# A change to a kernel

A Trainium2 kernel in raw Bass for eight cores. Each change is traced through the code before it is run; then its result is given, and at the end why.

## The inputs

From the reference program:

~~~python
kernel_name = 'mk_flamingo_gated_d2_seqx_r8_7cd373'
~~~

The reference program's inputs, by name, type and shape, before any split over the cores:

~~~text
x: float32 [4, 256, 256]
ctx_512: float32 [4, 256, 64]
g_xattn: float32 [2]
g_ffn: float32 [2]
L0_xattn_q_norm_w: float32 [256]
L0_xattn_k_norm_w: float32 [64]
L0_xattn_w_out: float32 [256, 256]
L0_ffn_w1: float32 [1024, 256]
L0_ffn_b1: float32 [1024]
L0_ffn_w2: float32 [256, 1024]
L0_ffn_b2: float32 [256]
L1_xattn_Wq: float32 [2048, 256]
L1_xattn_w_kc_q: float32 [16, 128, 192]
L1_xattn_w_kc_kv: float32 [16, 128, 64]
L1_xattn_W_qr: float32 [16, 192, 64]
L1_xattn_W_kr: float32 [16, 64, 64]
L1_xattn_Wo: float32 [256, 2048]
L1_ffn_router_w: float32 [64, 256]
L1_ffn_gate_up_proj: float32 [64, 128, 256]
L1_ffn_down_proj: float32 [64, 256, 64]
L1_ffn_shared_gate_w: float32 [64, 256]
L1_ffn_shared_up_w: float32 [64, 256]
L1_ffn_shared_down_w: float32 [256, 64]
L1_ffn_shared_expert_gate_w: float32 [1, 256]
~~~

## The kernel

This version passes the check below. Parts that the changes do not touch are left out, as marked.

~~~python
from contextlib import ExitStack
import numpy as np
import concourse.bass as bass
from concourse import mybir
ALU = mybir.AluOpType
ACT = mybir.ActivationFunctionType
AX = mybir.AxisListType
F32 = mybir.dt.float32
F32R = mybir.dt.float32r
BF16 = mybir.dt.bfloat16
P = 128
CORES = 8
SEQS, T, D = 4, 256, 256
HALVES = T // P
DC = 64
KD = D // P
KT = T // P
EPS = 1e-5
TINY = 1e-5
NEG = -1e30
ROUND = 12582912.0
QH, HD, GROUPS = 16, 16, 4
SETS = QH // GROUPS
STRIP = 2 * HD
HID = 1024
HK = HID // P
HALF = HID // 2
LH, LK, LQ, LR = 16, 128, 192, 64
HP = LH // 2
FCH = 2 * LQ // P
LHALF = LQ // 2
LCUT = P - LHALF
CW = DC + 1
FOLDW = (("wqr", FCH * P), ("wkr", P), ("wkckv", 2 * DC), ("wo", 2 * D))
QUERYW = (("wq", 2 * D), ("wkcq", 2 * LQ))
E, EI, TOPK = 64, 64, 8
QUAD = 4
QUADS = E // QUAD
QI = QUAD * EI
GW = KD * 2 * QI
QW = GW + 2 * D
RAW_QUADS, OWN_QUADS, FOLD_QUADS = 2, 4, 6
HI_SLOTS = 9
AHEAD = 5
CHUNK = GW // 4
RW = E + 1
SHARED = (("router", KD * RW), ("gate_up", KD * 2 * EI), ("down", D))
PARAMS = (("g", 4), ("qw", D), ("kw", DC), ("b1", HID), ("b2", D))
PARAMS_EARLY = 4 + D + DC
CONSTS = (("cos0", HD), ("sin0", HD), ("cos0k", KT * HD), ("sin0k", KT * HD), ("ident", P), ("causal", T),
          ("cosk", KT * DC), ("sink", KT * DC), ("cosq", FCH * P), ("sinq", FCH * P))
CONSTS_ROPE = 2 * HD + 2 * KT * HD
CONSTS_EARLY = CONSTS_ROPE + P + T
def offsets(table):
    at, out = 0, {}
    for name, w in table:
        out[name] = (at, w)
        at += w
    return out, at
def pair_order(a):
    lo, hi = (a[:, n * LHALF:(n + 1) * LHALF].reshape((LQ,) + a.shape[2:]) for n in range(2))
    return np.stack([lo[:P], hi[:P], np.concatenate([lo[P:], hi[P:]])])
def shape_constants(half):
    f32 = np.float32
    tabs, width = offsets(CONSTS)
    c = np.zeros((P, width), f32)
    def put(name, a):
        at, w = tabs[name]
        c[:, at:at + w] = np.asarray(a, f32).reshape(P, w)
    t = np.arange(T, dtype=f32)
    mine = slice(half * P, (half + 1) * P)
    def angles(dim):
        inv = (f32(1.0) / f32(10000.0) ** (np.arange(0, dim, 2, dtype=f32) / f32(dim))).astype(f32)
        return (t[:, None] * inv[None, :]).astype(f32)
    def by_tile(a):
        return a.reshape(KT, P, -1).transpose(1, 0, 2)
    def signed(s):
        h = s.shape[-1] // 2
        return np.concatenate([-s[:, :h], s[:, h:]], -1)
    put("ident", np.eye(P))
    put("causal", np.where(t[None, :] <= t[mine, None], 0.0, NEG))
    a0 = np.concatenate([angles(HD)] * 2, -1)
    scale = f32(HD ** -0.5)
    put("cos0", np.cos(a0)[mine] * scale)
    put("sin0", signed(np.sin(a0))[mine] * scale)
    put("cos0k", by_tile(np.cos(a0)))
    put("sin0k", by_tile(signed(np.sin(a0))))
    ak = np.repeat(angles(DC), 2, -1)
    put("cosk", by_tile(np.cos(ak)))
    put("sink", by_tile(signed(np.sin(ak))))
    aq = np.repeat(angles(LQ), 2, -1)[mine]
    cos, sin = np.cos(aq), np.sin(aq)
    cross = np.concatenate([sin[:, LHALF:], -sin[:, :LHALF]], -1)
    for name, a in (("cosq", cos), ("sinq", cross)):
        put(name, pair_order(np.stack([a.T, a.T])).transpose(1, 0, 2))
    return c
LAG = {"heads": 0, "queries": 0, "reduced": 1, "scores": 2, "turned": 3, "values": 4, "context": 5, "output": 6}
C_STEPS = HP + max(LAG.values())
PE_ORDER = (("heads", "turned", "context", "scores", "values", "queries", "output", "reduced"),
            ("heads", "turned", "context", "scores", "queries", "reduced", "values", "output"),
            ("turned", "scores", "reduced", "values", "output", "context"),
            ("scores", "turned", "context", "output", "values"),
            ("turned", "output", "values", "context"),
            ("values", "output", "context"),
            ("context", "output"))
ACT_ORDER = (("heads", "turned", "context", "scores", "reduced"),
             ("heads", "turned", "context", "scores", "reduced"),
             ("turned", "reduced", "scores", "context"))
DVE_ORDER = (("turned", "scores", "values", "queries"),
             ("turned", "scores", "queries", "values"),
             ("scores", "turned", "values"))
SPLIT_STEPS = (*range(0, 6), *range(HP + 1, HP + 5))
SPLIT_AT = {q - 1: q for q in range(AHEAD, QUADS)}
FOLD_KINDS = ("keys", "output")
FOLDS = HP * len(FOLD_KINDS)
FOLDED = {"set 1": 1, "set 2": 2, "set 3": 3, "set 4": 4, "norm": 8, "h1": 11, "turned": 12, "y": 16}
POINTS = list(FOLDED)
FOLD_BANK = (7, 7, 7, 3, 7, 4, 5, 3, 7, 6, 3, 1, 7, 6, 3, 1)
FOLD_BY_DVE = (7, 8, 9, 13, 15)
WARM = {"start": 24, "scores": 4, "attn": 3, "norm": 1, "gelu": 4, "y": 5, "router": 10}
def folds_before(point):
    n = POINTS.index(point)
    return FOLDED[POINTS[n - 1]] if n else 0
def folds_by(dve, end):
    return sum((n in FOLD_BY_DVE) == dve for n in range(end))
def last_fold_in(bank, end=FOLDS):
    return max((n for n in range(end) if FOLD_BANK[n] == bank), default=None)
def at_step(i, stage):
    p = i - LAG[stage]
    return (p,) if 0 <= p < HP else ()
def in_order(orders, i):
    stages = orders[min(max(i - (HP - 2), 0), len(orders) - 1)]
    return [(stage, p) for stage in stages for p in at_step(i, stage)]
def context_bank(p):
    return 4 if p == HP - 1 else 6
def values_bank(p):
    return 2 if p in (HP - 3, HP - 1) else 7
class OwnSteps:
    def __init__(self, eng, sem):
        self.eng, self.sem, self.n = eng, sem, 0
    def __call__(self, ins):
        self.n += 1
        ins.then_inc(self.sem, 1)
        self.eng.wait_ge(self.sem, self.n)
def flamingo_core(nc, x, ctx, consts, params, wout, w1, w2, fold_w, query_w, shared, experts, out):
    tabs, CONSTW = offsets(CONSTS)
    pars, PARW = offsets(PARAMS)
    fws, FW = offsets(FOLDW)
    qws, QRW = offsets(QUERYW)
    shas, SHW = offsets(SHARED)
    with ExitStack() as stack:
        def sb(name, shape, dt=F32):
            return stack.enter_context(nc.sbuf_tensor(name, shape, dt))
        def sem(name):
            return stack.enter_context(nc.semaphore(name))
        pair_bank = [stack.enter_context(nc.psum_tensor(f"pair_bank{i}", [P, 2, 512], F32)) for i in range(4)]
        bank = [pair_bank[i // 2][:, i % 2, :] for i in range(8)]
        with ExitStack() as room:
            def rsb(name, shape, dt=F32):
                return room.enter_context(nc.sbuf_tensor(name, shape, dt))
            w_raw, ternary = rsb("w_raw", [P, 2, KD * HID]), rsb("ternary", [P, 2 * KD * HID], BF16)
            fold_raw, query_raw = rsb("fold_raw", [P, HP * FW]), rsb("query_raw", [P, HP * QRW])
            own_quads = rsb("own_quads", [P, OWN_QUADS * QW])
            qk, mout = rsb("qk", [P, HP, FCH * P]), rsb("mout", [P, HP, D])
        w_low, w_high = sb("w_low", [P, RAW_QUADS * QW], F32R), sb("w_high", [P, 3 * KD * HID - RAW_QUADS * QW], F32R)
        fold_low, query_low = sb("fold_low", [P, HP * FW], F32R), sb("query_low", [P, HP * QRW], F32R)
        own_low = sb("own_low", [P, OWN_QUADS * QW], F32R)
        qk_high, mout_high = sb("qk_high", [P, HP * FCH * P], F32R), sb("mout_high", [P, HP * D], F32R)
        x_sb, ctx_sb = sb("x_sb", [P, D]), sb("ctx_sb", [P, KT, DC])
        c_sb, par = sb("c_sb", [P, CONSTW]), sb("par", [P, PARW])
        tg = sb("tg", [P, 4])
        stats, mv = sb("stats", [P, 6]), sb("mv", [P, 2])
        var_eps, rstd = sb("var_eps", [P, 1]), sb("rstd", [P, 1])
        xn = sb("xn", [P, D])
        filler = sb("filler", [P, 2 * T], BF16)
        ones = sb("ones", [P, P])
        table_warm = sb("table_warm", [P, 8])
        def const(name):
            at, w = tabs[name]
            return c_sb[:, at:at + w]
        def param(name):
            at, w = pars[name]
            return par[:, at:at + w]
        ident = const("ident")
        probs_all = sb("probs_all", [P, 4, 2 * T])
        probs = [probs_all[:, s].rearrange("p (j t) -> p j t", j=2) for s in range(4)]
        probsT_all = sb("probsT_all", [P, 4, 2, KT, P])
        probsT = [probsT_all[:, s] for s in range(4)]
        set_probs = [probs_all[:, 2 * n:2 * n + 2].rearrange("p s (j t) -> p (s j) t", t=T) for n in range(2)]
        set_probsT = [probsT_all[:, 2 * n:2 * n + 2].rearrange("p s j k t -> p (s j) k t") for n in range(2)]
        negmax = sb("negmax", [P, QH])
        w1q = ternary[:, 0:KD * HID].rearrange("p (k n) -> p k n", k=KD)
        w2q = ternary[:, KD * HID:].rearrange("p (k n) -> p k n", k=HK)
        w_abs = sb("w_abs", [P, 4])
        w_mean, w_scale = sb("w_mean", [P, 2]), sb("w_scale", [P, 2])
        unround = sb("unround", [P, 1])
        w2_gain, b2_gain = sb("w2_gain", [P, 1]), sb("b2_gain", [P, D])
        kvtmp = sb("kvtmp", [P, KT, DC])
        kv_r = sb("kv_r", [P, KT, 2 * DC + 1])
        keys_c = sb("keys_c", [P, T])
        sh_sb = sb("sh_sb", [P, SHW])
        def lat(p, name):
            room, table, width = (fold_raw, fws, FW) if name in fws else (query_raw, qws, QRW)
            at, w = table[name]
            return room[:, p * width + at:p * width + at + w]
        quad_rooms = ((own_quads[:], own_low[:], OWN_QUADS), (w_raw[:].rearrange("p n w -> p (n w)"), w_low[:], RAW_QUADS),
                      (fold_raw[:], fold_low[:], FOLD_QUADS), (query_raw[:], query_low[:], QUADS))
        def quad_place(q, part):
            for *room, count in quad_rooms:
                if q < count:
                    return room[part][:, q * QW:(q + 1) * QW]
                q -= count
        def quad(q):
            return quad_place(q, 0)
        def quad_lo(q):
            return quad_place(q, 1)
        def sha(name):
            at, w = shas[name]
            return sh_sb[:, at:at + w]
        with ExitStack() as room:
            def rsb(name, shape, dt=F32):
                return room.enter_context(nc.sbuf_tensor(name, shape, dt))
            ksq, kn, kr, ktmp = (rsb(n, [P, KT, DC]) for n in ("ksq", "kn", "kr", "ktmp"))
            rkr, rk = rsb("rkr", [P, 1 + KT]), rsb("rk", [P, 1 + KT])
            qrot, qtmp = rsb("qrot", [P, QH, HD]), rsb("qtmp", [P, QH, HD])
            q_strips, qT = rsb("q_strips", [P, SETS, GROUPS, STRIP]), rsb("qT", [P, SETS, P])
            k_strips, keysT = rsb("k_strips", [P, KT, GROUPS, STRIP]), rsb("keysT", [P, T])
            masked = [rsb(f"masked{n}", [P, GROUPS, T]) for n in range(2)]
            v_strips, one_strips = rsb("v_strips", [P, KT, 2, GROUPS, STRIP]), rsb("one_strips", [P, 2, STRIP])
            psum_inv = rsb("psum_inv", [P, P])
            oT = rsb("oT", [P, KD, P])
            wout_sb = rsb("wout_sb", [P, KD, D])
        with ExitStack() as room:
            maxc, guard, step, ascale, adeq = (rsb(n, [P, 1]) for n in ("maxc", "guard", "step", "ascale", "adeq"))
            x_biased, a_rnd = rsb("x_biased", [P, D]), rsb("a_rnd", [P, D])
            aT = rsb("aT", [P, KD, P], BF16)
            pre, hid = rsb("pre", [P, 2, HALF]), rsb("hid", [P, 2, HALF])
            h_rnd = pre
            hmax2 = rsb("hmax2", [P, 2])
            hstep, hscale, hdeq = (rsb(n, [P, 1]) for n in ("hstep", "hscale", "hdeq"))
            hqT = rsb("hqT", [P, 2, HALF], BF16)
        with ExitStack() as room:
            hT = rsb("hT", [P, KD, P])
            q_heads = [rsb(f"q_heads{n}", [P, 2, P]) for n in range(2)]
            own_cos = [rsb(f"own_cos{n}", [P, FCH, P]) for n in range(2)]
            partner_sin = [rsb(f"partner_sin{n}", [P, FCH, P]) for n in range(2)]
            q_pair = [rsb(f"q_pair{n}", [P, P]) for n in range(2)]
            lneg = rsb("lneg", [P, LH])
            linv = [rsb(f"linv{n}", [P, 2]) for n in range(2)]
            ctx_c = [rsb(f"ctx_c{n}", [P, 2, DC]) for n in range(2)]
            ctxT = [rsb(f"ctxT{n}", [P, P]) for n in range(2)]
            rmax, tsum, tinv, sgate = (rsb(n, [P, 1]) for n in ("rmax", "tsum", "tinv", "sgate"))
            rexp, chosen, comb = rsb("rexp", [P, E]), rsb("chosen", [P, E]), rsb("comb", [P, E])
            top8 = rsb("top8", [P, TOPK])
            silu = [rsb(f"silu{k}", [P, QI]) for k in range(2)]
            act_u = [rsb(f"act_u{k}", [P, QI]) for k in range(2)]
            act_w = [rsb(f"act_w{k}", [P, QI]) for k in range(2)]
            actT_shared = rsb("actT_shared", [EI, P])
            actT = [rsb(f"actT{k}", [P, 2, P]) for k in range(2)]
            hT_hi, hT_lo = (rsb(f"hT_{part}", [P, KD, P], F32R) for part in ("hi", "lo"))
            hi_first = rsb("hi_first", [P, GW], F32R)
        hi_slots = [hi_first[:], *(room[:, n * GW:(n + 1) * GW] for room, count in ((w_high, 3), (qk_high, 3), (mout_high, 2))
                                   for n in range(count))]
        def quad_hi(q):
            return hi_slots[q % HI_SLOTS]
        def split_chunks(q):
            return 4 * min(q + 1, AHEAD)
        def split_low(eng, q, lo, hi):
            return eng.tensor_tensor(quad_lo(q)[:, lo:hi], quad(q)[:, lo:hi], quad_hi(q).bitcast(F32)[:, lo:hi],
                                     ALU.subtract)
        def across(a, n):
            return a.unsqueeze(1).broadcast_to([P, n, a.shape[-1]])
        x_in, ctx_in, rope_in, c_in, par_in, c2_in, par2_in = (
            sem(n) for n in ("x_in", "ctx_in", "rope_in", "c_in", "par_in", "c2_in", "par2_in"))
        w1_in, w2_in, wout_in, sh_in, stored = (sem(n) for n in ("w1_in", "w2_in", "wout_in", "sh_in", "stored"))
        fold_in, query_in = ([sem(f"{n}_in{p}") for p in range(HP)] for n in ("fold", "query"))
        e_in = [sem(f"e_in{q}") for q in range(QUADS)]
        dve_own, pool_own, act_own = sem("dve_own"), sem("pool_own"), sem("act_own")
        ones_ready, tg_ready = sem("ones_ready"), sem("tg_ready")
        k_var, k_root, a_var, a_root, strips_zero, v_ready = (
            sem(n) for n in ("k_var", "k_root", "a_var", "a_root", "strips_zero", "v_ready"))
        kr_ready, q_ready, kT_ready, keysT_sb, qT_ready, qT_sb_dve, qT_sb_act = (
            sem(n) for n in ("kr_ready", "q_ready", "kT_ready", "keysT_sb", "qT_ready", "qT_sb_dve", "qT_sb_act"))
        scores_ready, negmax_ready, exp_done, pT_ready, pT_sb_dve, pT_sb_act, sums_ready, pv_done = (
            sem(n) for n in ("scores_ready", "negmax_ready", "exp_done", "pT_ready", "pT_sb_dve", "pT_sb_act", "sums_ready",
                             "pv_done"))
        oT_sb, wout_done, x1_done = (sem(n) for n in ("oT_sb", "wout_done", "x1_done"))
        w_abs_act, w_abs_dve, w_sum_ready, w_scale_ready, w_rounded, unround_ready, wq_ready, x_biased_ready = (
            sem(n) for n in ("w_abs_act", "w_abs_dve", "w_sum_ready", "w_scale_ready", "w_rounded", "unround_ready", "wq_ready",
                             "x_biased_ready"))
        b_var, b_root, a_rnd_ready, aT_ready, aT_sb = (
            sem(n) for n in ("b_var", "b_root", "a_rnd_ready", "aT_ready", "aT_sb"))
        h1_ready, pre_ready, gelu_done, h_rnd_ready, hT_turned, hqT_dve, hqT_act, y_ready, x2_done = (
            sem(n) for n in ("h1_ready", "pre_ready", "gelu_done", "h_rnd_ready", "hT_turned", "hqT_dve", "hqT_act",
                             "y_ready", "x2_done"))
        kv_ready, kvT_ready, keys_c_sb = (sem(n) for n in ("kv_ready", "kvT_ready", "keys_c_sb"))
        folded, fold_act, fold_dve = sem("folded"), sem("fold_act"), sem("fold_dve")
        c_var, c_root, xc_ready, hT_ready, hT_sb = (sem(n) for n in ("c_var", "c_root", "xc_ready", "hT_ready", "hT_sb"))
        heads_ready, heads_sb, lq_ready, lq_turned, roped, last_roped, qr_ready, q_pair_sb = (
            sem(n) for n in ("heads_ready", "heads_sb", "lq_ready", "lq_turned", "roped", "last_roped", "qr_ready", "q_pair_sb"))
# ... lines 301 to 394 left out
            def low_of_half(n):
                g.wait_ge(e_hi_ready, n + 1)
                for c in range(2 * (n % 2), 2 * (n % 2) + 2):
                    split_low(nc.gpsimd, n // 2, c * CHUNK, (c + 1) * CHUNK).then_inc(e_lo_pool, 1)
# ... lines 399 to 407 left out
        def root(act, var_ready, root_ready):
            act.wait_ge(var_ready, 1)
            nc.scalar.activation(rstd[:], var_eps[:], ACT.Sqrt).then_inc(root_ready, 1)
        warmed = []
        def warm(func):
            n = len(warmed)
            warmed.append(func)
            nc.scalar.activation(table_warm[:, n:n + 1], ones[:, 0:1], func)
        def evacuated(s):
            return s // 2 + 1
        def nums_place(c):
            return bank[6][:, 0:P]
        def sums_place(c):
            return bank[6][:, P:2 * P] if c == 0 else bank[0][:, 0:P]
        def fold_home(n):
            p, kind = n // len(FOLD_KINDS), FOLD_KINDS[n % len(FOLD_KINDS)]
            home = {"keys": qk, "output": mout}[kind][:, p]
            return home, bank[FOLD_BANK[n]][:, 0:home.shape[-1]]
        def folds_at(point, dve):
            return [n for n in range(folds_before(point), FOLDED[point]) if (n in FOLD_BY_DVE) == dve]
        @block.scalar
        def _(act):
# ... lines 430 to 432 left out
            act.wait_ge(ones_ready, 2)
            warm(ACT.Sqrt)
            act.wait_ge(k_var, 1)
            nc.scalar.activation(rk[:, 1:], rkr[:, 1:], ACT.Sqrt).then_inc(k_root, 1)
            act.wait_ge(a_var, 1)
            nc.scalar.activation(rk[:, 0:1], rkr[:, 0:1], ACT.Sqrt).then_inc(a_root, 1)
            act.wait_ge(par_in, 16)
            nc.scalar.activation(tg[:], param("g"), ACT.Tanh).then_inc(tg_ready, 1)
            def copy_folds(point):
                for n in folds_at(point, False):
                    act.wait_ge(folded, n + 1)
                    home, src = fold_home(n)
                    nc.scalar.copy(home, src).then_inc(fold_act, 1)
            act.wait_ge(kT_ready, 1)
            nc.scalar.copy(keysT[:], bank[4][:, 0:T]).then_inc(keysT_sb, 1)
            act.wait_ge(qT_ready, 2)
            nc.scalar.copy(qT[:, 2:4].rearrange("p s t -> p (s t)"), bank[6][:, 0:2 * P]).then_inc(qT_sb_act, 1)
            def exps(s):
                if s >= 2:
                    act.wait_ge(pT_ready, 2 * (s - 1))
                for g in range(GROUPS):
                    at = GROUPS * s + g
                    act.wait_ge(negmax_ready, at + 1)
                    nc.scalar.activation(set_probs[s % 2][:, g], masked[s % 2][:, g], ACT.Exp, bias=negmax[:, at:at + 1],
                                         scale=-1.0).then_inc(exp_done, 1)
            def evacuate_pT(s):
                act.wait_ge(pT_ready, 2 * s + 2)
                if s >= 2:
                    act.wait_ge(pv_done, s - 1)
                nc.scalar.copy(set_probsT[s % 2][:, 2:4].rearrange("p g k t -> p (g k t)"), bank[5]).then_inc(pT_sb_act, 1)
            def absolutes(n):
                act.wait_ge(w1_in, 16)
                spare = qk[:, HP // 2:].rearrange("p h c -> p (h c)")[:, 0:HID]
                if n > 0:
                    act.wait_ge(w_abs_act, n)
                nc.scalar.activation(spare, w_raw[:, 0, n * HID:(n + 1) * HID], ACT.Abs, accum_out=w_abs[:, n:n + 1]
                                     ).then_inc(w_abs_act, 1)
            for s in range(SETS + 1):
                if s < SETS:
                    exps(s)
                if s in (1, 2):
                    absolutes(s - 1)
                if s >= 1:
                    evacuate_pT(s - 1)
                if s >= 2:
                    copy_folds(f"set {s - 1}")
            def signs(n, rounded, lo, hi):
                act.wait_ge(w_rounded, rounded)
                return nc.scalar.activation(ternary[:, n * KD * HID + lo:n * KD * HID + hi], w_raw[:, n, lo:hi], ACT.Sign,
                                            bias=unround[:])
            act.wait_ge(unround_ready, 1)
            signs(0, 1, 0, HID)
            signs(0, 2, HID, KD * HID).then_inc(wq_ready, 1)
            warm(ACT.Sqrt)
            copy_folds("set 4")
            act.wait_ge(b_var, 1)
            nc.scalar.activation(guard[:], var_eps[:], ACT.Sqrt, scale=(TINY / 127.0) ** 2)
            root(act, b_var, b_root)
            copy_folds("norm")
            warm(ACT.Gelu)
            for n in range(2):
                act.wait_ge(pre_ready, n + 1)
                nc.scalar.activation(hid[:, n], pre[:, n], ACT.Gelu).then_inc(gelu_done, 1)
            signs(1, KD + 1, 0, KD * HID).then_inc(wq_ready, 1)
            act.wait_ge(hT_turned, 2)
            nc.scalar.activation(hqT[:, 1], bank[5], ACT.Copy, bias=-ROUND).then_inc(hqT_act, 1)
            warm(ACT.Sqrt)
            copy_folds("h1")
            copy_folds("turned")
            act.wait_ge(kvT_ready, 1)
            nc.scalar.copy(keys_c[:], bank[5][:, 0:T]).then_inc(keys_c_sb, 1)
            root(act, c_var, c_root)
            copy_folds("y")
            warm(ACT.Exp)
            def exps_c(p):
                act.wait_ge(lneg_ready, p + 1)
                if p >= 4:
                    act.wait_ge(lpT_ready, p - 3)
                for j in range(2):
                    h = 2 * p + j
                    last = nc.scalar.activation(probs[p % 4][:, j], bank[j][:, 0:T], ACT.Exp, bias=lneg[:, h:h + 1])
                last.then_inc(lexp_done, 1)
            def evacuate_lpT(p):
                act.wait_ge(lpT_ready, p + 1)
                if p >= 4:
                    act.wait_ge(lpv_done, p - 3)
                nc.scalar.copy(probsT[p % 4].rearrange("p j k t -> p (j k t)"), bank[5]).then_inc(lpT_act, 1)
            def evacuate_heads(p):
                act.wait_ge(heads_ready, p + 1)
                if p >= 2:
                    act.wait_ge(lq_ready, p - 1)
                nc.scalar.copy(q_heads[p % 2][:].rearrange("p j t -> p (j t)"), bank[7][:, 2 * P:4 * P]
                               ).then_inc(heads_sb, 1)
            def evacuate_q(p):
                act.wait_ge(qr_ready, p + 1)
                if p >= 2:
                    act.wait_ge(ls_ready, p - 1)
                nc.scalar.copy(q_pair[p % 2][:], bank[6][:, 0:P]).then_inc(q_pair_sb, 1)
            def evacuate_ctx(p):
                act.wait_ge(ctxT_ready, p + 1)
                if p >= 2:
                    act.wait_ge(lout_done, p - 1)
                nc.scalar.copy(ctxT[p % 2][:], bank[context_bank(p)][:, P:2 * P]).then_inc(ctxT_sb, 1)
            def split_high(q, half):
                act.wait_ge(e_in[q], 16)
                if 4 <= q < 7:
                    act.wait_ge(qr_ready, HP)
                if 7 <= q < HI_SLOTS:
                    act.wait_ge(lout_done, HP)
                if q >= HI_SLOTS:
                    act.wait_ge(gate_ready, q - HI_SLOTS + 2)
                cols = slice(half * GW // 2, (half + 1) * GW // 2)
                nc.scalar.copy(quad_hi(q)[:, cols], quad(q)[:, cols]).then_inc(e_hi_ready, 1)
            stages_act = {"heads": evacuate_heads, "turned": evacuate_lpT, "context": evacuate_ctx, "scores": exps_c,
                          "reduced": evacuate_q}
            for i in range(C_STEPS):
                for stage, p in in_order(ACT_ORDER, i):
                    if stage != "turned" or p % 2 == 1:
                        stages_act[stage](p)
                for n, step_of_half in enumerate(SPLIT_STEPS):
                    if step_of_half == i:
                        split_high(*divmod(n, 2))
            warm(ACT.Sqrt)
            root(act, d_var, d_root)
            warm(ACT.Exp)
            act.wait_ge(hTd_sb, 1)
            nc.scalar.copy(hT_hi[:].rearrange("p k t -> p (k t)"), hT[:].rearrange("p k t -> p (k t)")).then_inc(hT_hi_ready, 1)
            act.wait_ge(rmax_ready, 1)
            nc.scalar.activation(rexp[:], bank[6][:, 0:E], ACT.Exp, bias=rmax[:, 0:1]).then_inc(rexp_done, 1)
            nc.scalar.activation(sgate[:], bank[6][:, E:RW], ACT.Exp, scale=-1.0).then_inc(sgate_done, 1)
            warm(ACT.Silu)
            def gates(n):
                act.wait_ge(gate_ready, n + 1)
                if n >= 2:
                    act.wait_ge(act_ready, n - 1)
                w = EI if n == 0 else QI
                nc.scalar.activation(silu[n % 2][:, 0:w], bank[n % 3][:, 0:w], ACT.Silu).then_inc(silu_done, 1)
            def evacuate_act(n):
                act.wait_ge(actT_ready, n + 1)
                src = bank[4 + n % 2]
                if n == 0:
                    nc.scalar.copy(actT_shared[:], src[0:EI, 0:P]).then_inc(actT_sb, 1)
                else:
                    if n >= 3:
                        act.wait_ge(down_done, n - 1)
                    nc.scalar.copy(actT[n % 2][:].rearrange("p c t -> p (c t)"), src[:, 0:2 * P]).then_inc(actT_sb, 1)
            for n in range(QUADS + 1):
                if n >= 2:
                    evacuate_act(n - 2)
                if n in SPLIT_AT:
                    split_high(SPLIT_AT[n], 0)
                gates(n)
                if n in SPLIT_AT:
                    split_high(SPLIT_AT[n], 1)
            for n in range(QUADS - 1, QUADS + 1):
                evacuate_act(n)
        @block.tensor
        def _(pe):
            def fold_keys(p, dst):
                for f in range(FCH):
                    last = nc.tensor.matmul(dst[:, f * P:(f + 1) * P], lat(p, "wqr")[:, f * P:(f + 1) * P],
                                            lat(p, "wkr"), start=True, stop=True)
                return last
            def fold_output(p, dst):
                wkckv = lat(p, "wkckv").rearrange("p (j d) -> p j d", j=2)
                wo = lat(p, "wo").rearrange("p (j d) -> p j d", j=2)
                for j in range(2):
                    last = nc.tensor.matmul(dst[j * DC:(j + 1) * DC], wkckv[:, j], wo[:, j], start=True, stop=True)
                return last
            def copied_out(b, end=FOLDS):
                n = last_fold_in(b, end)
                if n is not None:
                    copy_done(n)
            def copy_done(n):
                by_dve = n in FOLD_BY_DVE
                pe.wait_ge(fold_dve if by_dve else fold_act, folds_by(by_dve, n + 1))
            def folds(point):
                for n in range(folds_before(point), FOLDED[point]):
                    p, kind = n // len(FOLD_KINDS), FOLD_KINDS[n % len(FOLD_KINDS)]
                    pe.wait_ge(fold_in[p], 16)
                    if FOLD_BANK[n] == 3:
                        pe.wait_ge(negmax_ready, QH)
                    if FOLD_BANK[n] == 6:
                        pe.wait_ge(aT_sb, 1)
                    if FOLD_BANK[n] in (4, 5):
                        pe.wait_ge(pT_sb_dve, SETS)
                        pe.wait_ge(pT_sb_act, SETS)
                    if FOLD_BANK[n] == 1:
                        pe.wait_ge(pre_ready, 2)
                    copied_out(FOLD_BANK[n], n)
                    {"keys": fold_keys, "output": fold_output}[kind](p, fold_home(n)[1]).then_inc(folded, 1)
            def keep_clock(count, free_bank):
                for _ in range(count):
                    nc.tensor.matmul(free_bank, filler[:, 0:P], filler[:], start=True, stop=True)
            pe.wait_ge(ones_ready, 1)
            keep_clock(WARM["start"], bank[2])
            pe.wait_ge(c_in, 16)
            pe.wait_ge(kr_ready, 1)
            for i in range(KT):
                last = nc.tensor.transpose(bank[4][:, i * P:(i + 1) * P], k_strips[:, i].rearrange("p g d -> p (g d)"), ident)
            last.then_inc(kT_ready, 1)
            pe.wait_ge(q_ready, 1)
            for s in range(SETS):
                last = nc.tensor.transpose(bank[5 + s // 2][:, s % 2 * P:(s % 2 + 1) * P],
                                           q_strips[:, s].rearrange("p g d -> p (g d)"), ident)
                if s % 2 == 1:
                    last.then_inc(qT_ready, 1)
            strip = lambda g: slice(g * STRIP, (g + 1) * STRIP)
            def scores(s):
                if s == 0:
                    pe.wait_ge(keysT_sb, 1)
                    pe.wait_ge(qT_sb_dve, 1)
                else:
                    pe.wait_ge(negmax_ready, GROUPS * s)
                if s == 2:
                    pe.wait_ge(qT_sb_act, 1)
                for g in range(GROUPS):
                    last = nc.tensor.matmul(bank[g][:, 0:T], qT[strip(g), s], keysT[strip(g)], start=True, stop=True)
                last.then_inc(scores_ready, 1)
            def turn_probs(s, half):
                if s >= 1:
                    pe.wait_ge((pT_sb_dve, pT_sb_act)[half], s)
                dst = bank[4 + half].rearrange("p (j k t) -> p j k t", j=2, k=KT)
                for j in range(2):
                    g = 2 * half + j
                    pe.wait_ge(exp_done, GROUPS * s + g + 1)
                    for k in range(KT):
                        last = nc.tensor.transpose(dst[:, j, k], set_probs[s % 2][:, g, k * P:(k + 1) * P], ident)
                last.then_inc(pT_ready, 1)
            def values(s):
                c, n = divmod(s, 2)
                if s == 0:
                    pe.wait_ge(v_ready, 4)
                    pe.wait_ge(qT_sb_act, 1)
                if s == 2:
                    pe.wait_ge(negmax_ready, QH)
                    pe.wait_ge(oT_sb, 1)
                pe.wait_ge(pT_sb_dve, s + 1)
                pe.wait_ge(pT_sb_act, s + 1)
                for part in range(2):
                    for k in range(KT):
                        for g in range(GROUPS):
                            stationary = one_strips[:, n] if part == 0 else v_strips[:, k, n, g]
                            opens = n == 0 and k == 0 and (part == 0 or c == 1)
                            last = nc.tensor.matmul((sums_place, nums_place)[part](c)[strip(g)], stationary,
                                                    set_probsT[n][:, g, k], start=opens,
                                                    stop=(n == 1 and k == KT - 1), skip_group_check=True)
                    if part == 0 and n == 1:
                        last.then_inc(sums_ready, 1)
                last.then_inc(pv_done, 1)
            scores(0)
            keep_clock(WARM["scores"], bank[7])
            scores(1)
            def weight_sum(n):
                pe.wait_ge(ones_ready, 2)
                pe.wait_ge((w_abs_act, w_abs_dve)[n], 2)
                for half in range(2):
                    at = 2 * n + half
                    last = nc.tensor.matmul(bank[1 + n][:, 0:1], ones[:], w_abs[:, at:at + 1], start=(half == 0), stop=(half == 1))
                last.then_inc(w_sum_ready, 1)
            for s in range(SETS + 1):
                if s < SETS:
                    turn_probs(s, 0)
                    turn_probs(s, 1)
                if s == SETS - 1:
                    pe.wait_ge(negmax_ready, QH)
                    weight_sum(0)
                if s + 2 < SETS:
                    scores(s + 2)
                if s >= 1:
                    values(s - 1)
                    folds(f"set {s}")
            keep_clock(WARM["attn"], bank[1])
            pe.wait_ge(wout_in, 16)
            for k in range(KD):
                pe.wait_ge(oT_sb, k + 1)
                last = nc.tensor.matmul(bank[1][:, 0:D], oT[:, k], wout_sb[:, k], start=(k == 0), stop=(k == KD - 1))
            last.then_inc(wout_done, 1)
            weight_sum(1)
            folds("norm")
            pe.wait_ge(oT_sb, 2)
            keep_clock(WARM["norm"], bank[0])
            pe.wait_ge(a_rnd_ready, 1)
            for k in range(KD):
                last = nc.tensor.transpose(bank[6][:, k * P:(k + 1) * P], a_rnd[:, k * P:(k + 1) * P], ident)
            last.then_inc(aT_ready, 1)
            pe.wait_ge(aT_sb, 1)
            for n in range(2):
                if n == 0:
                    pe.wait_ge(wq_ready, 1)
                for k in range(KD):
                    last = nc.tensor.matmul(bank[n], aT[:, k], w1q[:, k, n * HALF:(n + 1) * HALF],
                                            start=(k == 0), stop=(k == KD - 1))
                last.then_inc(h1_ready, 1)
            folds("h1")
            keep_clock(WARM["gelu"], bank[2])
            for bank_next in (4, 5):
                copied_out(bank_next)
            for n in range(2):
                pe.wait_ge(h_rnd_ready, n + 1)
                for c in range(HK // 2):
                    last = nc.tensor.transpose(bank[4 + n][:, c * P:(c + 1) * P], h_rnd[:, n, c * P:(c + 1) * P], ident)
                last.then_inc(hT_turned, 1)
            folds("turned")
            pe.wait_ge(wq_ready, 2)
            pe.wait_ge(hqT_dve, 1)
            for c in range(HK):
                n, at = c // (HK // 2), c % (HK // 2) * P
                if c == HK // 2:
                    pe.wait_ge(hqT_act, 1)
                last = nc.tensor.matmul(bank[2][:, 0:D], hqT[:, n, at:at + P], w2q[:, c],
                                        start=(c == 0), stop=(c == HK - 1))
            last.then_inc(y_ready, 1)
            pe.wait_ge(kv_ready, 1)
            for i in range(KT):
                last = nc.tensor.transpose(bank[5][:, i * P:(i + 1) * P], kv_r[:, i, 0:2 * DC], ident)
            last.then_inc(kvT_ready, 1)
            folds("y")
            keep_clock(WARM["y"], bank[0])
            pe.wait_ge(xc_ready, 1)
            pe.wait_ge(hqT_dve, 1)
            for k in range(KD):
                last = nc.tensor.transpose(bank[4][:, k * P:(k + 1) * P], xn[:, k * P:(k + 1) * P], ident)
            last.then_inc(hT_ready, 1)
            def heads(p):
                pe.wait_ge(query_in[p], 16)
                if p == 0:
                    pe.wait_ge(hT_sb, 1)
                    copied_out(7)
                for before in at_step(p + LAG["heads"] - 1, "values"):
                    pe.wait_ge(ctx_ready, before + 1)
                wq = lat(p, "wq").rearrange("p (k j l) -> p k j l", k=KD, j=2)
                for j in range(2):
                    for dk in range(KD):
                        last = nc.tensor.matmul(bank[7][:, (2 + j) * P:(3 + j) * P], wq[:, dk, j], hT[:, dk],
                                                start=(dk == 0), stop=(dk == KD - 1))
                last.then_inc(heads_ready, 1)
            def queries(p):
                pe.wait_ge(heads_sb, p + 1)
                if p >= 1:
                    pe.wait_ge(lq_turned, p)
                w, q = lat(p, "wkcq"), q_heads[p % 2]
                at = 0
                for f, j, lo, hi in ((0, 0, 0, LHALF), (1, 0, 0, LHALF), (0, 1, LHALF, P), (1, 1, LHALF, P), (2, 1, 0, P)):
                    last = nc.tensor.matmul(bank[2][lo:hi, f * P:(f + 1) * P], w[:, at:at + hi - lo], q[:, j],
                                            start=True, stop=True)
                    at += hi - lo
                last.then_inc(lq_ready, 1)
            def reduced(p):
                if p < HP - 1:
                    pe.wait_ge(roped, p + 1)
                else:
                    pe.wait_ge(last_roped, 1)
                copy_done(len(FOLD_KINDS) * p)
                if p == 0:
                    copied_out(6)
                for before in at_step(p + LAG["reduced"], "context"):
                    pe.wait_ge(ctxT_sb, before + 1 if p < HP - 1 else before)
                if p >= 1:
                    pe.wait_ge(q_pair_sb, p)
                for f in range(FCH):
# ... lines 794 to 796 left out
            def scores_c(p):
                if p == 0:
                    copied_out(1)
                    pe.wait_ge(keys_c_sb, 1)
                pe.wait_ge(q_pair_sb, p + 1)
                if p >= 1:
                    pe.wait_ge(lexp_done, p)
                for j in range(2):
                    rows = slice(j * DC, (j + 1) * DC)
                    last = nc.tensor.matmul(bank[j][:, 0:T], q_pair[p % 2][rows], keys_c[rows], start=True, stop=True)
                last.then_inc(ls_ready, 1)
            def turn_probs_c(p):
                pe.wait_ge(lexp_done, p + 1)
                if p >= 2:
                    pe.wait_ge((lpT_dve, lpT_act)[p % 2], evacuated(p - 2))
                dst = bank[4 + p % 2].rearrange("p (j k t) -> p j k t", j=2, k=KT)
                for j in range(2):
                    for k in range(KT):
                        last = nc.tensor.transpose(dst[:, j, k], probs[p % 4][:, j, k * P:(k + 1) * P], ident)
                last.then_inc(lpT_ready, 1)
# ... lines 817 to 829 left out
            def turn_context(p):
                pe.wait_ge(ctx_ready, p + 1)
                pe.wait_ge(q_pair_sb, HP if p + LAG["context"] >= HP else p + LAG["context"] - LAG["reduced"])
                if 1 <= p < HP - 1:
                    pe.wait_ge(ctxT_sb, p)
                nc.tensor.transpose(bank[context_bank(p)][:, P:2 * P],
                                    ctx_c[p % 2][:].rearrange("p j d -> p (j d)"), ident).then_inc(ctxT_ready, 1)
            def output(p):
                pe.wait_ge(ctxT_sb, p + 1)
                copy_done(len(FOLD_KINDS) * p + 1)
                if p == 0:
                    copied_out(3)
                nc.tensor.matmul(bank[3][:, 0:D], ctxT[p % 2][:], mout[:, p], start=(p == 0), stop=(p == HP - 1)
                                 ).then_inc(lout_done, 1)
            stages = {"heads": heads, "queries": queries, "reduced": reduced, "scores": scores_c, "turned": turn_probs_c,
                      "values": values_c, "context": turn_context, "output": output}
            for i in range(C_STEPS):
                for stage, p in in_order(PE_ORDER, i):
                    stages[stage](p)
            keep_clock(WARM["router"], bank[0])
            pe.wait_ge(xd_ready, 1)
            for k in range(KD):
# ... lines 852 to 854 left out
            pe.wait_ge(hTd_sb, 1)
            router = sha("router").rearrange("p (k e) -> p k e", k=KD)
            for k in range(KD):
                last = nc.tensor.matmul(bank[6][:, 0:RW], hT[:, k], router[:, k], start=(k == 0), stop=(k == KD - 1))
            last.then_inc(logits_ready, 1)
            def gates_ups(n):
# ... lines 861 to 883 left out
            def turn_act(n):
                pe.wait_ge(act_ready, n + 1)
                dst = bank[4 + n % 2]
                if n == 0:
                    last = nc.tensor.transpose(dst[0:EI, 0:P], act_w[0][:, 0:EI], ident)
                else:
                    if n >= 2:
                        pe.wait_ge(actT_sb, n - 1)
                    for c in range(2):
                        last = nc.tensor.transpose(dst[:, c * P:(c + 1) * P], act_w[n % 2][:, c * P:(c + 1) * P], ident)
                last.then_inc(actT_ready, 1)
            def down(n):
                acc = bank[7][:, 0:D]
                pe.wait_ge(actT_sb, n + 1)
                if n == 0:
                    nc.tensor.matmul(acc, actT_shared[:], sha("down")[0:EI], start=True, stop=False).then_inc(down_done, 1)
                    return
                for c in range(2):
                    at = GW + c * D
                    last = nc.tensor.matmul(acc, actT[n % 2][:, c], quad(n - 1)[:, at:at + D], start=False,
                                            stop=(n == QUADS and c == 1))
                last.then_inc(down_done, 1)
# ... lines 906 to 914 left out
        def statistics(own, var_ready):
            own(nc.vector.bn_stats(stats[:], x_sb[:]))
            own(nc.vector.bn_aggr(mv[:], stats[:]))
            nc.vector.tensor_scalar(var_eps[:], mv[:, 1:2], EPS, None, ALU.add).then_inc(var_ready, 1)
        def normalised(own, dve, root_ready, done):
            dve.wait_ge(root_ready, 1)
            own(nc.vector.reciprocal(rstd[:], rstd[:]))
            nc.vector.tensor_scalar(xn[:], x_sb[:], mv[:, 0:1], rstd[:], ALU.subtract, ALU.mult).then_inc(done, 1)
        @block.vector
        def _(dve):
# ... lines 925 to 952 left out
            def maxima(s):
                dve.wait_ge(scores_ready, s + 1)
                if s == 0:
                    dve.wait_ge(c_in, 16)
                if s >= 2:
                    dve.wait_ge(exp_done, GROUPS * (s - 1))
                for g in range(GROUPS):
                    at = GROUPS * s + g
                    nc.vector.tensor_tensor_reduce(masked[s % 2][:, g], bank[g][:, 0:T], const("causal"), -1.0, -NEG,
                                                   ALU.add, ALU.min, accum_out=negmax[:, at:at + 1]).then_inc(negmax_ready, 1)
            def evacuate_pT(s):
                dve.wait_ge(pT_ready, 2 * s + 1)
                if s >= 2:
                    dve.wait_ge(pv_done, s - 1)
                nc.vector.tensor_copy(set_probsT[s % 2][:, 0:2].rearrange("p g k t -> p (g k t)"), bank[4]).then_inc(pT_sb_dve, 1)
            def normalise_sets(c):
                if c == 0:
                    dve.wait_ge(pv_done, 2)
                dve.wait_ge(sums_ready, c + 1)
                own(nc.vector.reciprocal(psum_inv[:], sums_place(c)))
                dve.wait_ge(pv_done, 2 * c + 2)
                nc.vector.tensor_tensor(oT[:, c], nums_place(c), psum_inv[:], ALU.mult).then_inc(oT_sb, 1)
            def copy_folds(point):
                for n in folds_at(point, True):
                    dve.wait_ge(folded, n + 1)
                    home, src = fold_home(n)
                    nc.vector.tensor_copy(home, src).then_inc(fold_dve, 1)
            def w2_absolutes(n):
                dve.wait_ge(w2_in, 16)
                nc.vector.tensor_reduce(w_abs[:, 2 + n:3 + n], w_raw[:, 1, n * HID:(n + 1) * HID], AX.X, ALU.add,
                                        apply_absolute_value=True).then_inc(w_abs_dve, 1)
            def weight_scale(n):
                dve.wait_ge(w_sum_ready, n + 1)
                own(nc.vector.tensor_scalar(w_mean[:, n:n + 1], bank[1 + n][:, 0:1], 1.0 / (D * HID), TINY, ALU.mult, ALU.max))
                nc.vector.reciprocal(w_scale[:, n:n + 1], w_mean[:, n:n + 1]).then_inc(w_scale_ready, 1)
# ... lines 988 to 1015 left out
            nc.vector.tensor_scalar(aT[:].rearrange("p k t -> p (k t)"), bank[6][:, 0:D], -ROUND, None, ALU.add
                                    ).then_inc(aT_sb, 1)
            copy_folds("norm")
            dve.wait_ge(par2_in, 16)
            for n in range(2):
# ... lines 1021 to 1035 left out
            nc.vector.tensor_scalar(hqT[:, 0], bank[4], -ROUND, None, ALU.add).then_inc(hqT_dve, 1)
            copy_folds("h1")
            copy_folds("turned")
            dve.wait_ge(y_ready, 1)
            dve.wait_ge(x_biased_ready, 1)
# ... lines 1041 to 1066 left out
            def maxima_c(p):
                dve.wait_ge(ls_ready, p + 1)
                nc.vector.tensor_reduce(lneg[:, 2 * p:2 * p + 2], pair_bank[0][:, :, 0:T],
                                        AX.X, ALU.max, negate=True).then_inc(lneg_ready, 1)
            def evacuate_lpT(p):
                dve.wait_ge(lpT_ready, p + 1)
                if p >= 4:
                    dve.wait_ge(lpv_done, p - 3)
                nc.vector.tensor_copy(probsT[p % 4].rearrange("p j k t -> p (j k t)"), bank[4]).then_inc(lpT_dve, 1)
            def normalise(p):
                dve.wait_ge(lpv_done, p + 1)
                if p >= 2:
                    dve.wait_ge(ctxT_ready, p - 1)
                both = bank[values_bank(p)][:, 0:2 * CW].rearrange("p (j d) -> p j d", d=CW)
                own(nc.vector.reciprocal(linv[p % 2][:], both[:, :, DC]))
                nc.vector.tensor_tensor(ctx_c[p % 2][:], both[:, :, 0:DC],
                                        linv[p % 2][:].unsqueeze(2).broadcast_to([P, 2, DC]), ALU.mult
                                        ).then_inc(ctx_ready, 1)
            stages_dve = {"turned": evacuate_lpT, "scores": maxima_c, "values": normalise, "queries": turn}
            for i in range(C_STEPS):
                for stage, p in in_order(DVE_ORDER, i):
                    if stage != "turned" or p % 2 == 0:
                        stages_dve[stage](p)
            dve.wait_ge(lout_done, HP)
# ... lines 1091 to 1132 left out
def laid_out(f):
    c = np.ascontiguousarray
    def rows(*vs):
        return c(np.broadcast_to(np.concatenate([v.reshape(-1) for v in vs])[None], (P, sum(v.size for v in vs))))
    def kmajor(w):
        return w.T.reshape(-1, P, w.shape[0]).transpose(1, 0, 2)
    def pairs_by_row(w, rows_axis):
        w = w.reshape((HP, 2) + w.shape[1:])
        return w.transpose(0, 2, 1, 3).reshape(HP, w.shape[2], -1)
    wqr = f["L1_xattn_W_qr"]
    both = np.zeros((HP, 2, LQ, P), wqr.dtype)
# ... lines 1144 to 1156 left out
    flat = lambda a: a.reshape(P, -1)
    router = np.concatenate([f["L1_ffn_router_w"], f["L1_ffn_shared_expert_gate_w"]], 0)
    gate_up = np.concatenate([f["L1_ffn_shared_gate_w"], f["L1_ffn_shared_up_w"]], 0)
    sdown = np.zeros((P, D), gate_up.dtype)
    sdown[:EI] = f["L1_ffn_shared_down_w"].T
    shared = np.concatenate([flat(kmajor(router)), flat(kmajor(gate_up)), sdown], 1)
    gu = f["L1_ffn_gate_up_proj"].reshape(QUADS, QUAD, 2, EI, KD, P).transpose(0, 5, 4, 2, 1, 3).reshape(QUADS, P, -1)
    dn = f["L1_ffn_down_proj"].transpose(0, 2, 1).reshape(QUADS, 2, P, D).transpose(0, 2, 1, 3).reshape(QUADS, P, -1)
# ... lines 1165 to 1174 left out
ARGS = ("x", "ctx", "consts", "params", "wout", "w1", "w2", "fold_w", "query_w", "shared", "experts")
def kernel(**inputs):
    import concourse.bacc as bacc
    from concourse.bass_utils import run_bass_kernel_spmd
    nc = bacc.Bacc("TRN2", target_bir_lowering=False, num_devices=CORES)
    per_core = laid_out({k: np.asarray(v) for k, v in inputs.items()})
    args = [nc.dram_tensor(k, per_core[0][k].shape, mybir.dt.from_np(per_core[0][k].dtype), kind="ExternalInput").ap()
            for k in ARGS]
    out = nc.dram_tensor("y", (P, D), F32, kind="ExternalOutput").ap()
    flamingo_core(nc, *args, out)
    r = run_bass_kernel_spmd(nc, per_core, core_ids=list(range(CORES)))
    return np.stack([r.results[core]["y"] for core in range(CORES)]).reshape(SEQS, T, D)
~~~

## The check

Each version is built for the chip and then run in the instruction-level simulator with its race detector on. The run must end, and the outputs must be finite and agree with the reference within bounds. A version can fail by a data race, a semaphore race, a deadlock, NaN or inf, wrong values, a read of memory that it has not written, or a refusal by the build. The simulator fills memory that was never written with NaN and refuses most reads of bytes that still belong to an earlier tile.

## Change 1, to the kernel above

~~~diff
--- before.py
+++ after.py
@@ -113,11 +113,11 @@
 SPLIT_AT = {q - 1: q for q in range(AHEAD, QUADS)}
 FOLD_KINDS = ("keys", "output")
 FOLDS = HP * len(FOLD_KINDS)
-FOLDED = {"set 1": 1, "set 2": 2, "set 3": 3, "set 4": 4, "norm": 8, "h1": 11, "turned": 12, "y": 16}
+FOLDED = {"set 1": 1, "set 2": 2, "set 3": 4, "set 4": 5, "norm": 9, "h1": 12, "turned": 13, "y": 16}
 POINTS = list(FOLDED)
-FOLD_BANK = (7, 7, 7, 3, 7, 4, 5, 3, 7, 6, 3, 1, 7, 6, 3, 1)
-FOLD_BY_DVE = (7, 8, 9, 13, 15)
-WARM = {"start": 24, "scores": 4, "attn": 3, "norm": 1, "gelu": 4, "y": 5, "router": 10}
+FOLD_BANK = (7, 7, 7, 3, 2, 7, 4, 5, 3, 7, 6, 3, 1, 7, 6, 3)
+FOLD_BY_DVE = (7, 8, 9, 10, 13, 15)
+WARM = {"start": 24, "scores": 4, "attn": 3, "norm": 1, "gelu": 4, "y": 1, "router": 10}
 def folds_before(point):
     n = POINTS.index(point)
     return FOLDED[POINTS[n - 1]] if n else 0
@@ -610,7 +610,7 @@
                 for n in range(folds_before(point), FOLDED[point]):
                     p, kind = n // len(FOLD_KINDS), FOLD_KINDS[n % len(FOLD_KINDS)]
                     pe.wait_ge(fold_in[p], 16)
-                    if FOLD_BANK[n] == 3:
+                    if FOLD_BANK[n] in (2, 3):
                         pe.wait_ge(negmax_ready, QH)
                     if FOLD_BANK[n] == 6:
                         pe.wait_ge(aT_sb, 1)
~~~

### Trace

1. The diff, hunk by hunk.
 - `FOLDED`: the cumulative ends become 1, 2, 4, 5, 9, 12, 13, 16.
 - `FOLD_BANK`: a 2 enters at index 4 and later entries shift by one; the last 1 drops off.
 - `FOLD_BY_DVE`: 10 joins; this touches the `fold_dve` and `fold_act` counts.
 - `WARM["y"]`: 5 becomes 1, fewer filler matmuls into bank 0.
 - `folds`: the `negmax_ready` wait now also covers bank 2.

2. The new schedule by (fold, bank) is:
 - set 1 (0,7); set 2 (1,7); set 3 (2,7), (3,3); set 4 (4,2)
 - norm (5,7), (6,4), (7,5), (8,3)
 - h1 (9,7), (10,6), (11,3)
 - turned (12,1)
 - y (13,7), (14,6), (15,3)

 There are sixteen banks for `FOLDS` = 16. DVE copies 7, 8, 9, 10, 13 and 15; ACT copies the other ten.

3. Fold 3, bank 3, at set 3. Could scores still be unread there? `pe.wait_ge(negmax_ready, QH)` stands at s = 3 before `weight_sum(0)` and again in `folds`, so all 16 DVE maxima are done. ACT copies folds 2 and 3 at s = 4 through `copy_folds("set 3")`. Closed.

4. Fold 4, bank 2, earlier users. They are the start filler, `scores(s)` with g = 2, and DVE's maxima. The widened `if FOLD_BANK[n] in (2, 3):` waits for 16, which closes this side. `copied_out(2, 4)` finds no earlier fold and adds no wait.

5. Fold 4, bank 2, later users. It is a keys fold with p = 2, so it writes `bank[2][:, 0:384]`. Its reader is ACT: `copy_folds("set 4")` stands after `act.wait_ge(unround_ready, 1)` and two `signs` calls, which wait for `w_rounded` 1 and 2. After the fold, PE issues `keep_clock(WARM["attn"], bank[1])`, the wout matmuls into bank 1, then `weight_sum(1)`. That last call writes `bank[1 + n][:, 0:1]`, which is `bank[2][:, 0:1]`, column 0 of fold 4's result. Is the write held until `nc.scalar.copy(home, src)` is done?

6. PE's waits between fold 4 and that write are `wout_in` 16, `oT_sb` 1 and 2, `ones_ready` 2, and `w_abs_dve` 2. None is `fold_act`. `wout_in` is a DMA, `ones_ready` is old, and ACT itself waits for `ones_ready` 2 at its start. `oT_sb` comes from `normalise_sets`, whose printed waits are `pv_done` and `sums_ready`, both PE counts. `w_abs_dve` comes from `w2_absolutes`, whose printed wait is `w2_in`. DVE's call order around these is left out, so a roundabout order cannot be excluded line by line. Among ACT's printed increments after the copy, the first besides `fold_act` is `b_root`, which needs `b_var`, the statistics after the wout result. No printed line makes PE wait on it before `weight_sum(1)`.

7. The next PE copy wait is in `folds("norm")`, after `weight_sum(1)`. For fold 5, `copied_out(7, 5)` finds fold 2 and asks `fold_act` ≥ folds_by(False, 3) = 3. Fold 4's copy is the fifth ACT copy, so even this wait does not cover it. Before the change bank 2 had no fold, and `weight_sum(1)` needed no such wait.

8. The consequence is a PE write to bank 2 on all partitions against an ACT read of the same bank, with column 0 in common. If PE wins, `qk[:, 2]` column 0 receives the sum of the W2 absolutes. DVE's `weight_scale(1)` also reads `bank[1 + n][:, 0:1]` after `w_sum_ready` 2. The Trainium skill's PSUM page says that two different engines in one bank and quadrant collide, reads against reads included.

9. Later reuse of bank 2: the gelu filler comes after fold 9, whose `copied_out(7, 9)` waits for fold 5's ACT copy. ACT issues that after fold 4's, and the skill calls the ACT queue strict FIFO. Closed for the filler and for `y_ready`.

10. Remaining folds:
 - Fold 8 into `qk[:, 4]` overlaps the `spare` of `absolutes`; `weight_sum(0)` waits for `w_abs_act` 2 before it. Closed.
 - Fold 11 waits for fold 8, `fold_dve` 2, and DVE copies that at norm. Closed.
 - Fold 10 waits for `aT_sb`. Fold 14 waits for it with `fold_dve` 4, copied at h1 after `hqT_dve`, whose PE input is issued earlier, so there is no cycle.
 - Fold 12 waits for `pre_ready` 2, and `scores_c` has `copied_out(1)`.
 - `WARM["y"]` only shortens filler.

11. Forecast: the waits stay satisfiable, so the run should proceed. The first fault met should be the unordered pair in bank 2, fold 4's ACT copy against `weight_sum(1)`. Wrong values in one `qk` column depend on timing and rank below it. The one reservation is the left-out DVE order.

Verdict before the run: it fails with a data race (chance of passing: 5 in 100).

### Result

The version failed with a data race.

~~~text
PsumBankConflict: PSUM bank conflict (core 0): PE WRITE(pair_bank1) and the earlier Activation READ(pair_bank1) both use PSUM bank 2, partitions 0-31, and nothing orders them: the earlier instruction is Activation instruction #38 and engine PE is only synchronized with Activation instructions through #32.
Prior Instruction I-282 : ACT TensorCopy wait:S[folded]>=5 out=[dt.float32@qk_set+768:[[3072, 128], [1, 384]]] in=[dt.float32@pair_bank1_set:[[1024, 128], [1, 384]]]  update:S[fold_act]++1
Current Instruction I-840 :  PE Matmult wait:S[w_abs_dve]>=2 out=[dt.float32@pair_bank1_set:[[1024, 128], [1, 1]]] in=[dt.float32@w_abs_set+2:[[4, 128], [1, 1]], dt.float32@ones_set:[[128, 128], [1, 128]]] start_tensor_calc=True stop_tensor_calc=False tile_size=(128, 128) tile_position=(0, 0) 
~~~

## Trying a fix

Steps 5 to 8 found it: I-840 is `weight_sum(1)` on `w_abs_dve` 2, and I-282 is ACT's fold 4 copy behind `folded` 5. PE must wait for `fold_act` 5 before writing bank 2; a wait inside `weight_sum` leaves the new schedule whole.

~~~diff
--- before.py
+++ after.py
@@ -687,4 +687,5 @@
                 pe.wait_ge(ones_ready, 2)
                 pe.wait_ge((w_abs_act, w_abs_dve)[n], 2)
+                copied_out(1 + n, FOLDED["set 4"])
                 for half in range(2):
                     at = 2 * n + half
~~~

For n = 1, `copied_out(2, 5)` finds fold 4 and waits for `fold_act` 5, the fifth ACT copy; for n = 0, bank 1 has no fold below 5 and no wait is added. DVE's read follows `w_sum_ready` 2, so it is ordered too. The new risk is a cycle: the copy stands behind `unround_ready` and `w_rounded` 2, whose producers are left out. These likely need only the first weight's scale, so a deadlock is unlikely. Chance of passing: 90 in 100.

The patched version passed the check.

The run confirms that `copied_out(1 + n, FOLDED["set 4"])` orders the two bank 2 accesses and that the wait can be met; the patched version was not run on a chip. The patch cures the fault and keeps the whole change. It gives up an overlap: `weight_sum(1)` now stands behind ACT's two `signs` calls. The forecast's "likely need only the first weight's scale" guessed at left-out lines; the pass shows only that no cycle arises.

## Why change 1 failed

The deciding rule comes from the Trainium skill's PSUM page: two engines may not access one bank and quadrant at the same time, and the hardware does not arbitrate. Before the change no fold was placed in bank 2, so `weight_sum(1)` had no copy to wait for. A chip is exposed too: an overlap raises `PSUM_COLLISION` with wrong reads, and an early PE write corrupts column 0 of `qk[:, 2]`.

The trace in hindsight. The forecast was right. Steps 5 to 7 decided it, and they hold.

Step 6 rested partly on the left-out DVE order. The message settles that doubt: PE is not synchronized with the ACT copy when it reaches the write, so no roundabout order covers the pair.

To carry over. When a temporary result moves into another PSUM bank, list every later writer and reader of that bank, including one-column uses such as `bank[1 + n][:, 0:1]`, and, for each on another engine that touches the same partition quadrants, find what orders it after the evacuating copy; a wait for the bank's earlier users does not cover them.
